# A change to a kernel

A Trainium2 kernel in raw Bass. Each change is traced through the code before it is run; then its result is given, and at the end why.

## The inputs

The reference program's inputs, by name, type and shape:

~~~text
L0_attn_x: float32 [16, 256, 128]
L0_attn_ln1_w: float32 [128]
L0_attn_ln1_b: float32 [128]
L0_attn_Wqk: float32 [32, 128]
L0_attn_bqk: float32 [32]
L0_attn_Wv: float32 [256, 128]
L0_attn_bv: float32 [256]
L0_attn_Wg: float32 [256, 128]
L0_attn_bg: float32 [256]
L0_attn_Wo: float32 [128, 256]
L0_attn_bo: float32 [128]
L0_attn_ln2_w: float32 [128]
L0_attn_ln2_b: float32 [128]
L0_attn_gamma: float32 [4, 32]
L0_attn_beta: float32 [4, 32]
L0_attn_pos_emb: float32 [65]
L0_ffn_Wr: float32 [128, 8]
L0_ffn_br: float32 [8]
L0_ffn_W1: float32 [8, 128, 512]
L0_ffn_b1: float32 [8, 512]
L0_ffn_g1: float32 [8, 512]
L0_ffn_be1: float32 [8, 512]
L0_ffn_W2: float32 [8, 512, 128]
L0_ffn_b2: float32 [8, 128]
L0_ffn_g2: float32 [8, 128]
L0_ffn_be2: float32 [8, 128]
L1_attn_Wd_q_w: float32 [128, 64]
L1_attn_Wd_q_b: float32 [64]
L1_attn_Wu_q_w: float32 [64, 128]
L1_attn_Wu_q_b: float32 [128]
L1_attn_Wq_r_w: float32 [64, 128]
L1_attn_Wq_r_b: float32 [128]
L1_attn_Wk_r_w: float32 [128, 128]
L1_attn_Wk_r_b: float32 [128]
L1_attn_Wd_kv_w: float32 [128, 64]
L1_attn_Wd_kv_b: float32 [64]
L1_attn_Wu_k_w: float32 [64, 128]
L1_attn_Wu_k_b: float32 [128]
L1_attn_Wu_v_w: float32 [64, 128]
L1_attn_Wu_v_b: float32 [128]
L1_attn_Wo_w: float32 [128, 128]
L1_attn_Wo_b: float32 [128]
L1_ffn_gate_w: float32 [8, 128]
L1_ffn_experts_gate_up: float32 [8, 352, 128]
L1_ffn_experts_down: float32 [8, 128, 176]
L1_ffn_shared_gate_w: float32 [352, 128]
L1_ffn_shared_up_w: float32 [352, 128]
L1_ffn_shared_down_w: float32 [128, 352]
L1_ffn_shared_expert_gate_w: float32 [1, 128]
~~~

## The kernel

This version passes the check below. Parts that the changes do not touch are left out, as marked.

~~~python
from collections import namedtuple
from contextlib import ExitStack
import numpy as np
import concourse.bass as bass
from concourse import mybir
F32 = mybir.dt.float32
F32R = mybir.dt.float32r
U32 = mybir.dt.uint32
I32 = mybir.dt.int32
ALU = mybir.AluOpType
ACT = mybir.ActivationFunctionType
AX = mybir.AxisListType
# ... lines 13 to 15 left out
TG = 4
# ... lines 17 to 19 left out
F = 512
# ... lines 21 to 27 left out
        self.sem, self.base = sem, 0
    def at(self, n):
        return n + self.base
# ... lines 31 to 33 left out
def begin(eng, p, phase):
# ... lines 35 to 37 left out
    if phase:
        eng.wait_ge(p.phase_end.sem, ENGINES * phase)
def end(eng, p):
    eng.drain().then_inc(p.phase_end.sem, 1)
class Space:
    def __init__(self, tensor, at=0):
        self.tensor, self.at = tensor, at
# ... lines 45 to 59 left out
def ln_stats(dve, p, g, n=TG):
    dve.wait_ge(p.ln_free.sem, p.ln_free.at(g))
    dve.sem_inc(p.dve_passed.sem, 1)
    for j in range(n):
        dve.bn_stats(p.ln_st[:, j, :], p.X[:, g * n + j, :]).then_inc(p.ln_stat.sem, 1)
    dve.wait_ge(p.ln_stat.sem, p.ln_stat.at(2 * n * g + n))
    dve.sem_inc(p.dve_passed.sem, 1)
    for j in range(n):
        dve.bn_aggr(p.ln_mv[:, j, :], p.ln_st[:, j, :]).then_inc(p.ln_stat.sem, 1)
# ... lines 69 to 119 left out
def router_top(dve, p, g, bank, n):
# ... lines 121 to 126 left out
    dve.sem_inc(p.dve_passed.sem, 1)
# ... lines 128 to 152 left out
TOP = 2
REGION = B * S + P
SLOT_TILES = TOP * NT + E
UNITS = SLOT_TILES // TG
# ... lines 157 to 174 left out
    pe.matmul(out, p.before, m, start=True, stop=False)
# ... lines 176 to 186 left out
def route_stats_dve(dve, p, g, par, first=False):
    if not first:
        dve.wait_ge(p.ln_free.sem, p.ln_free.at(g - 1))
    dve.sem_inc(p.dve_passed.sem, 1)
# ... lines 191 to 193 left out
    dve.sem_inc(p.dve_passed.sem, 1)
# ... lines 195 to 201 left out
def route_apply_dve(dve, p, g, par, xn, width, first=False):
    if not first:
        dve.wait_ge(p.sent[par].sem, p.sent[par].at(8 * TG * TOP * (g - par)))
# ... lines 205 to 209 left out
def route_top_dve(dve, p, g, n_log):
# ... lines 211 to 215 left out
    dve.sem_inc(p.dve_passed.sem, 1)
# ... lines 217 to 225 left out
    for k in range(TOP):
# ... lines 227 to 231 left out
def route_weights_dve(dve, p, g, over):
# ... lines 233 to 237 left out
    dve.scalar_tensor_tensor(out=p.weight[:, bass.ds(g * TG, TG), :], in0=p.rt_e[:, :, 0:TOP], scalar=0.5,
                             in1=p.rt_r[:].unsqueeze(2).to_broadcast([P, TG, TOP]),
                             op0=ALU.mult, op1=ALU.mult).then_inc(p.route_w.sem, 1)
def route_rows_dve(dve, p, g, par):
    tiles_g = bass.ds(g * TG, TG)
    dve.wait_ge(p.route_pos.sem, p.route_pos.at(g + 1))
    dve.tensor_tensor(p.rt_q[:], p.bk[5][:, 0:TG * E].rearrange("p (j e) -> p j e", e=E),
                      p.region0.unsqueeze(1).to_broadcast([P, TG, E]), ALU.add).then_inc(p.route_row.sem, 1)
    dve.tensor_reduce(p.rt_c[:], p.chosen[:].rearrange("p j e -> p e j"), AX.X, ALU.add).then_inc(p.route_cnt.sem, 1)
    dve.wait_ge(p.route_row.sem, p.route_row.at(4 * g + 1))
    dve.tensor_tensor(p.rt_t[:], p.sel[:, :, tiles_g, :], p.rt_q[:].unsqueeze(1).to_broadcast([P, TOP, TG, E]),
                      ALU.mult).then_inc(p.route_row.sem, 1)
    dve.wait_ge(p.route_row.sem, p.route_row.at(4 * g + 2))
    dve.tensor_reduce(p.row[:, :, tiles_g], p.rt_t[:], AX.X, ALU.add).then_inc(p.route_row.sem, 1)
    dve.wait_ge(p.route_row.sem, p.route_row.at(4 * g + 3))
    dve.sem_inc(p.dve_passed.sem, 1)
    dve.tensor_copy(p.send_row[:, par], p.row[:, :, tiles_g]).then_inc(p.route_row.sem, 1)
    dve.wait_ge(p.route_cnt.sem, p.route_cnt.at(2 * g + 1))
    dve.tensor_tensor(p.counts[:], p.counts[:], p.rt_c[:], ALU.add).then_inc(p.route_cnt.sem, 1)
def route_send_pool(pool, p, g, par, xn):
    pool.wait_ge(p.route_row.sem, p.route_row.at(4 * g + 4))
    pool.sem_inc(p.pool_passed.sem, 1)
    for k in range(TOP):
# ... lines 261 to 266 left out
def route_end_dve(dve, p):
    f, n = p.fin, [0]
    def done(ins):
# ... lines 270 to 274 left out
    done(dve.tensor_copy(p.en[:], p.bk[4][:, 0:E]))
    dve.wait_ge(f.sem, f.at(n[0]))
    done(dve.tensor_tensor(p.e_gt[:], p.en[:].unsqueeze(2).to_broadcast([P, E, NT]),
                           p.tile0[:, 0:NT].unsqueeze(1).to_broadcast([P, E, NT]), ALU.is_gt))
    done(dve.tensor_tensor(p.e_zero[:], p.en[:], p.region0, ALU.add))
    dve.wait_ge(f.sem, f.at(n[0]))
    done(dve.tensor_copy(p.zero_row[:], p.e_zero[:]))
    done(dve.tensor_reduce(p.e_nt[:], p.e_gt[:], AX.X, ALU.add))
    dve.wait_ge(f.sem, f.at(n[0]))
    done(dve.tensor_tensor(p.e_upto[:], p.upto8.rearrange("p (a b) -> p a b", b=E),
                           p.e_nt[:].unsqueeze(1).to_broadcast([P, E, E]), ALU.mult))
    done(dve.tensor_scalar(p.e_skip[:], p.e_nt[:], float(-P), float(REGION), ALU.mult, ALU.add))
    dve.wait_ge(f.sem, f.at(n[0]))
    done(dve.tensor_reduce(p.e_cum[:], p.e_upto[:], AX.X, ALU.add))
    dve.wait_ge(f.sem, f.at(n[0]))
    done(dve.tensor_tensor(p.t_ge, p.iota72.unsqueeze(2).to_broadcast([P, SLOT_TILES, E]),
                           by_tile(p.e_cum[:]), ALU.is_ge))
    done(dve.tensor_tensor(p.e_first[:], p.e_cum[:], p.e_nt[:], ALU.subtract))
    dve.wait_ge(f.sem, f.at(n[0]))
    done(dve.tensor_reduce(p.t_ex[:], p.t_ge, AX.X, ALU.add))
    done(dve.tensor_tensor(p.t_skip, p.t_ge, by_tile(p.e_skip[:]), ALU.mult))
    done(dve.scalar_tensor_tensor(out=p.e_move[:], in0=p.e_first[:], scalar=float(P), in1=p.region0,
                                  op0=ALU.mult, op1=ALU.subtract))
    dve.wait_ge(f.sem, f.at(n[0]))
    done(dve.tensor_scalar(p.t_exw[:, 1:1 + SLOT_TILES], p.t_ex[:], float(E - 1), None, ALU.min))
    done(dve.tensor_reduce(p.t_row[:], p.t_skip, AX.X, ALU.add))
    dve.wait_ge(f.sem, f.at(n[0]))
    done(dve.scalar_tensor_tensor(out=p.tile_row[:], in0=p.iota72, scalar=float(P), in1=p.t_row[:],
                                  op0=ALU.mult, op1=ALU.add))
    four = "p (u j) -> p u j"
    for a in range(2):
        done(dve.tensor_tensor(p.t_pack[:, a], p.t_exw[:, a * TG:a * TG + SLOT_TILES].rearrange(four, j=TG),
                               p.places[:, a * TG:(a + 1) * TG].unsqueeze(1).to_broadcast([P, UNITS, TG]), ALU.mult))
    dve.wait_ge(f.sem, f.at(n[0]))
    for a in range(2):
        done(dve.tensor_reduce(p.t_word[:, a], p.t_pack[:, a], AX.X, ALU.add))
    dve.wait_ge(f.sem, f.at(n[0]))
    done(dve.tensor_tensor(p.word[:], p.t_word[:, 0], p.t_word[:, 1], ALU.add))
    assert n[0] == NFIN
def combine_rows_dve(dve, p):
    c = p.comb_row
    dve.wait_ge(p.fin.sem, p.fin.at(NFIN))
    dve.tensor_tensor(p.c_move, p.sel[:].rearrange("p k t e -> p (k t) e"),
                      p.e_move[:].unsqueeze(1).to_broadcast([P, TOP * NT, E]), ALU.mult).then_inc(c.sem, 1)
    dve.wait_ge(c.sem, c.at(1))
    dve.tensor_reduce(p.c_row[:], p.c_move, AX.X, ALU.add).then_inc(c.sem, 1)
    dve.wait_ge(c.sem, c.at(2))
    dve.tensor_tensor(p.out_row[:].rearrange("p k t -> p (k t)"), p.row[:].rearrange("p k t -> p (k t)"), p.c_row[:],
                      ALU.add).then_inc(c.sem, 1)
def combine_rows_pool(pool, p, g):
    pool.wait_ge(p.comb.sem, p.comb.at(TOP * TG * g))
    pool.sem_inc(p.pool_passed.sem, 1)
    pool.tensor_copy(p.take_row[:], p.out_row[:, :, bass.ds(g * TG, TG)]).then_inc(p.comb_idx.sem, 1)
def combine_pool(pool, p, g, taken, k):
    pool.wait_ge(p.comb_idx.sem, p.comb_idx.at(g + 1))
    pool.sem_inc(p.pool_passed.sem, 1)
    for j in range(TG):
        pool.indirect_dma_start(taken[k][:, j * D:(j + 1) * D], None, p.ys,
                                bass.IndirectOffsetOnAxis(ap=p.take_row[:, k, j:j + 1], axis=0)).then_inc(p.got.sem, 16)
def combine_group_pool(pool, p, g, taken):
    combine_rows_pool(pool, p, g)
    for k in range(TOP):
        combine_pool(pool, p, g, taken, k)
def combine_begin_pool(pool, p, taken):
# ... lines 339 to 347 stand in the diff
            dve.scalar_tensor_tensor(out=x, in0=taken[k][:, j * D:(j + 1) * D], scalar=p.weight[:, bass.ds(g * TG + j, 1), k],
                                     in1=x, op0=ALU.mult, op1=ALU.add).then_inc(p.comb.sem, 1)
def zero_rows_sp(sp, p):
    sp.wait_ge(p.fin.sem, p.fin.at(4))
    rows = [sp.value_load(p.zero_row[0:1, e:e + 1], min_val=0, max_val=E * REGION) for e in range(E)]
    for par in range(2):
        sp.wait_ge(p.sent[par].sem, p.sent[par].at(8 * TOP * NT))
    for row in rows:
        sp.dma_start(p.xs[bass.ds(row, P), :], p.zeros[:]).then_inc(p.zeroed.sem, 16)
def tiles_load_sp(sp, p, k, par, first=False):
    rows = [sp.value_load(p.tile_row[0:1, bass.ds(k * TG + j, 1)], min_val=0, max_val=XS_ROWS - P) for j in range(TG)]
    if first:
        sp.wait_ge(p.zeroed.sem, p.zeroed.at(16 * E))
    else:
        sp.wait_ge(p.xt.sem, p.xt.at(k - 1))
    for j, row in enumerate(rows):
        sp.dma_start(p.slots[:, par, j, :], p.xs[bass.ds(row, P), :]).then_inc(p.loaded[par].sem, 16)
def tiles_store_sp(sp, p, k, par):
    sp.wait_ge(p.pl_u.sem, p.pl_u.at(NU * (k + 1)))
    sp.dma_start(p.ys.rearrange("(t p) d -> p t d", p=P)[:, bass.ds(k * TG, TG), :], p.yo[:, par])\
      .then_inc(p.ystored[par].sem, 16)
STORE_LAG = 6
def moe_sp(sp, p):
    zero_rows_sp(sp, p)
    sp.wait_ge(p.fin.sem, p.fin.at(NFIN))
    for k in range(STORE_LAG):
        tiles_load_sp(sp, p, k, k % 2, k < 2)
    with sp.Fori(STORE_LAG // 2, UNITS // 2) as i:
        for m in range(2):
            tiles_load_sp(sp, p, 2 * i + m, m)
            tiles_store_sp(sp, p, 2 * i + m - STORE_LAG, m)
    for k in range(UNITS - STORE_LAG, UNITS):
        tiles_store_sp(sp, p, k, k % 2)
NA, NB, NC = 8, 13, 4
NR, NGT, NU = 2, 2, 2 * TG
def expert_of(word, n):
    return (word >> (BITS * n)) & (E - 1)
def unit_word(eng, p, k):
    return eng.value_load(p.word[0:1, bass.ds(k, 1)], min_val=0, max_val=2 ** (BITS * (TG + 3)) - 1)
def unit_x_pe(pe, p, k, par):
    pe.wait_ge(p.loaded[par].sem, p.loaded[par].at(8 * TG * (k - par + 2)))
    pe.wait_ge(p.xld.sem, p.xld.at(k))
    for j in range(TG):
        ins = pe.transpose(p.bk[6][:, j * P:(j + 1) * P], p.slots[:, par, j, :], p.ident)
    ins.then_inc(p.xt.sem, 1)
def moe_t1(pe, p, k, par, e, j):
    if j == 0:
        pe.wait_ge(p.xld.sem, p.xld.at(k + 1))
    c = slice(j * P, (j + 1) * P)
    out = p.bk[j % 2][:]
    w = bass.ds(e * F, F)
    pe.matmul(out, p.xh[:, par, c], p.w1h[:, w], start=True, stop=False)
    pe.matmul(out, p.xh[:, par, c], p.w1l[:, w], start=False, stop=False)
    pe.matmul(out, p.xl[:, par, c], p.w1h[:, w], start=False, stop=True).then_inc(p.hid.sem, 1)
def moe_t2(pe, p, k, j, first):
    pe.wait_ge(p.act_r.sem, p.act_r.at(4 * k + j + 1))
    if not first or j >= 2:
        pe.wait_ge(p.act_t.sem, p.act_t.at(4 * k + j - 1))
    for c in range(FC):
        ins = pe.transpose(p.bk[2 + j % 2][:, c * P:(c + 1) * P], p.r[:, j, c * P:(c + 1) * P], p.ident)
    ins.then_inc(p.hidT.sem, 1)
def moe_t3(pe, p, k, e, par, j):
    pe.wait_ge(p.act_t.sem, p.act_t.at(4 * k + j + 1))
    for c in range(FC):
        ins = pe.matmul(p.bk[4 + par][:, j * P:(j + 1) * P], p.rT[:, j % 2, c * P:(c + 1) * P],
                        p.w2c[:, bass.ds((e * FC + c) * D, D)], start=(c == 0), stop=(c == FC - 1))
    ins.then_inc(p.outl.sem, 1)
def moe_pe_unit(pe, p, k, par, first=False, ahead=True, last=False):
    word = unit_word(pe, p, k)
    for j in range(TG):
        moe_t2(pe, p, k, j, first and par == 0)
        if j == 0 and not (first and par == 0):
            moe_t3(pe, p, k - 1, expert_of(word, 0), 1 - par, TG - 1)
        if j == 1 and not first:
            pe.wait_ge(p.dve_b.sem, p.dve_b.at(NB * (k - 2) + 4))
        if j >= 1:
            moe_t3(pe, p, k, expert_of(word, j), par, j - 1)
        if j < 2:
            moe_t1(pe, p, k, par, expert_of(word, j + 3), j + 2)
        elif not last:
            moe_t1(pe, p, k + 1, 1 - par, expert_of(word, j + 3), j - 2)
        if j == 0 and ahead:
            unit_x_pe(pe, p, k + 2, par)
    if last:
        moe_t3(pe, p, k, expert_of(word, TG), par, TG - 1)
def moe_experts_pe(pe, p):
# ... lines 434 to 436 left out
    word = unit_word(pe, p, 0)
    for j in range(2):
        moe_t1(pe, p, 0, 0, expert_of(word, j + 1), j)
    for k in range(2):
        moe_pe_unit(pe, p, k, k, first=True)
    with pe.Fori(1, UNITS // 2 - 1) as i:
        moe_pe_unit(pe, p, 2 * i, 0)
        moe_pe_unit(pe, p, 2 * i + 1, 1)
    moe_pe_unit(pe, p, UNITS - 2, 0, ahead=False)
    moe_pe_unit(pe, p, UNITS - 1, 1, ahead=False, last=True)
# ... lines 447 to 452 left out
def moe_act_unit(act, p, k, par, ahead=True, last=False):
# ... lines 454 to 464 left out
def moe_experts_act(act, p):
# ... lines 466 to 469 left out
    with act.Fori(0, UNITS // 2 - 1) as i:
        moe_act_unit(act, p, 2 * i, 0)
        moe_act_unit(act, p, 2 * i + 1, 1)
    moe_act_unit(act, p, UNITS - 2, 0, ahead=False)
    moe_act_unit(act, p, UNITS - 1, 1, ahead=False, last=True)
# ... lines 475 to 477 left out
def moe_a(dve, p, k, par):
# ... lines 479 to 482 left out
    dve.sem_inc(p.dve_passed.sem, 1)
    for j in range(TG):
        dve.bn_aggr(p.mv1[:, par, j, :], p.st1[:, par, j, :]).then_inc(p.dve_a.sem, 1)
def moe_b(dve, p, k, par, first=False):
    word = unit_word(dve, p, k)
    dve.wait_ge(p.outl.sem, p.outl.at(4 * k + 4))
    dve.wait_ge(p.pl_r.sem, p.pl_r.at(NR * k + 2))
    if not first:
        dve.wait_ge(p.pl_u.sem, p.pl_u.at(NU * (k - 1)))
    y = p.y[:, par]
    for j in range(TG):
        dve.scalar_tensor_tensor(out=y[:, j, :], in0=p.bk[4 + par][:, j * P:(j + 1) * P],
                                 scalar=p.rs1[:, par, j:j + 1], in1=p.c2b[:, bass.ds(expert_of(word, j + 1) * D, D)],
                                 op0=ALU.mult, op1=ALU.add).then_inc(p.dve_b.sem, 1)
    dve.wait_ge(p.dve_b.sem, p.dve_b.at(NB * k + 4))
    dve.tensor_scalar(flat(y), flat(y), 0.0, None, ALU.max).then_inc(p.dve_b.sem, 1)
    dve.wait_ge(p.dve_b.sem, p.dve_b.at(NB * k + 5))
    for j in range(TG):
        dve.bn_stats(p.st2[:, j, :], y[:, j, :]).then_inc(p.dve_b.sem, 1)
    dve.wait_ge(p.dve_b.sem, p.dve_b.at(NB * k + 9))
    dve.sem_inc(p.dve_passed.sem, 1)
    for j in range(TG):
        dve.bn_aggr(p.mv2[:, par, j, :], p.st2[:, j, :]).then_inc(p.dve_b.sem, 1)
def moe_c(dve, p, k, par):
    dve.wait_ge(p.pl_g.sem, p.pl_g.at(NGT * k + 2))
    y = p.y[:, par]
    for j in range(TG):
        dve.tensor_scalar(y[:, j, :], y[:, j, :], p.mv2[:, par, j, 0:1], p.rs2[:, par, j:j + 1],
                          ALU.subtract, ALU.mult).then_inc(p.dve_c.sem, 1)
def moe_dve_unit(dve, p, k, par, ahead=True):
    moe_a(dve, p, k, par)
    if ahead:
        unit_x_low(dve, p, k + 2, par)
    moe_c(dve, p, k - 2, par)
    moe_b(dve, p, k - 1, 1 - par)
def moe_experts_dve(dve, p):
    for k in range(2):
        unit_x_low(dve, p, k, k)
    combine_rows_dve(dve, p)
    moe_a(dve, p, 0, 0)
    unit_x_low(dve, p, 2, 0)
    moe_a(dve, p, 1, 1)
    unit_x_low(dve, p, 3, 1)
    moe_b(dve, p, 0, 0, first=True)
    moe_a(dve, p, 2, 0)
    unit_x_low(dve, p, 4, 0)
    moe_c(dve, p, 0, 0)
    moe_b(dve, p, 1, 1, first=True)
    moe_dve_unit(dve, p, 3, 1)
    with dve.Fori(2, UNITS // 2 - 1) as i:
        moe_dve_unit(dve, p, 2 * i, 0)
# ... lines 534 to 542 stand in the diff
    pool.wait_ge(p.pl_r.sem, p.pl_r.at(NR * k + 1))
    pool.tensor_tensor(p.rs1[:, par, :], p.ve1[:, par, :], p.neg_half[:, 0:TG], ALU.pow).then_inc(p.pl_r.sem, 1)
def moe_g(pool, p, k, par):
    pool.wait_ge(p.dve_b.sem, p.dve_b.at(NB * k + NB))
# ... lines 547 to 568 stand in the diff
    moe_r(pool, p, 1, 1)
    moe_g(pool, p, 0, 0)
    for k in range(2, 4):
        moe_pool_unit(pool, p, k, k % 2, first=True)
# ... lines 573 to 581 stand in the diff
        route_x_pe(pe, p, g + 1, 1 - par, p.xn, E)
    if weights:
        moe_last_row_pe(pe, p, g)
        moe_weights_pe(pe, p, g)
def moe_pe(pe, p, weights):
    route_x_pe(pe, p, 0, 0, p.xn, E)
    with pe.Fori(0, NG // 2 - 1) as i:
        moe_pe_group(pe, p, 2 * i, 0, weights)
        moe_pe_group(pe, p, 2 * i + 1, 1, weights)
    moe_pe_group(pe, p, NG - 2, 0, weights)
    moe_pe_group(pe, p, NG - 1, 1, weights, last=True)
    route_end_pe(pe, p)
    if weights:
        pe.wait_ge(p.wts.sem, p.wts.at(NWT * E))
    moe_experts_pe(pe, p)
def moe_act_group(act, p, g, weights, last=False):
    route_exp_act(act, p, g)
    if not last:
        route_x_act(act, p, g + 1)
    if weights:
        moe_weights_act(act, p, g)
def moe_act(act, p, weights):
    route_x_act(act, p, 0)
    moe_act_group(act, p, 0, weights)
    with act.Fori(1, NG - 1) as g:
        moe_act_group(act, p, g, weights)
    moe_act_group(act, p, NG - 1, weights, last=True)
# ... lines 609 to 617 stand in the diff
    if weights:
        moe_weights_dve(dve, p, g)
def moe_dve(dve, p, weights, prepare):
    dve.memset(p.counts[:], 0.0).then_inc(p.route_init.sem, 1)
    dve.wait_ge(p.route_init.sem, p.route_init.at(1))
    route_stats_dve(dve, p, 0, 0, True)
    if weights:
        moe_router_weights_dve(dve, p)
        dve.wait_ge(p.xload.sem, p.xload.at(16))
    route_stats_dve(dve, p, 1, 1, True)
    route_apply_dve(dve, p, 0, 0, p.xn, P - 1, True)
    moe_dve_group(dve, p, 0, 0, weights, first=True)
    moe_dve_group(dve, p, 1, 1, weights)
    with dve.Fori(1, NG // 2 - 1) as i:
        moe_dve_group(dve, p, 2 * i, 0, weights)
        moe_dve_group(dve, p, 2 * i + 1, 1, weights)
    moe_dve_group(dve, p, NG - 2, 0, weights, ahead=1)
    moe_dve_group(dve, p, NG - 1, 1, weights, ahead=0)
    if weights:
        c2b = p.c2b[:].rearrange("p (e d) -> p e d", d=D)
        dve.wait_ge(p.wcopy.sem, p.wcopy.at(3 * E))
        dve.tensor_tensor(c2b, c2b, p.c2s, ALU.add).then_inc(p.wshift.sem, 1)
        dve.wait_ge(p.wshift.sem, p.wshift.at(1))
    route_end_dve(dve, p)
    if prepare:
        sw_weights_dve(dve, p)
    moe_experts_dve(dve, p)
def moe_pool_group(pool, p, g, par, ahead=True):
    route_send_pool(pool, p, g, par, p.xn)
    if ahead:
        route_scale_pool(pool, p, g + 2, par)
def moe_pool(pool, p):
    for g in range(2):
        route_scale_pool(pool, p, g, g)
    with pool.Fori(0, NG // 2 - 1) as i:
        moe_pool_group(pool, p, 2 * i, 0)
        moe_pool_group(pool, p, 2 * i + 1, 1)
    moe_pool_group(pool, p, NG - 2, 0, ahead=False)
    moe_pool_group(pool, p, NG - 1, 1, ahead=False)
    pool.wait_ge(p.dma_norm.sem, p.dma_norm.at(32))
    moe_experts_pool(pool, p)
NWT = 4
def moe_router_weights_dve(dve, p):
    dve.scalar_tensor_tensor(out=p.wr_f, in0=p.wr_last, scalar=p.neg_but_last, in1=p.wr_f,
                             op0=ALU.mult, op1=ALU.add).then_inc(p.wrouter.sem, 1)
def moe_weights_dve(dve, p, e):
    s = p.wts
    f = bass.ds(e * F, F)
    chunks = "p (c d) -> p c d"
    if isinstance(e, int) and e == 0:
        dve.wait_ge(p.dma_first.sem, p.dma_first.at(16 * 2))
    elif isinstance(e, int) and e == 1:
# ... lines 670 to 681 left out
def moe_weights_act(act, p, e):
    s, f = p.wcopy, bass.ds(e * F, F)
    if isinstance(e, int) and e == 0:
# ... lines 685 to 696 left out
def moe_weights_pe(pe, p, e):
    pe.wait_ge(p.wts.sem, p.wts.at(NWT * e + 1))
    for c in range(FC):
        ins = pe.matmul(p.bk[0][:, 0:D], p.ones_f[:], p.w2c[:, bass.ds((e * FC + c) * D, D)],
                        start=(c == 0), stop=(c == FC - 1))
    ins.then_inc(p.wpe.sem, 1)
    pe.wait_ge(p.wcopy.sem, p.wcopy.at(3 * e + 1))
    for c in range(FC):
        ins = pe.matmul(p.bk[2][:, 0:D], p.be1s[:, c * P:(c + 1) * P], p.sc[:, bass.ds((e * FC + c) * D, D)],
                        start=(c == 0), stop=(c == FC - 1))
    ins.then_inc(p.wpe.sem, 1)
I1, SI = 176, 352
ROWS = E * I1 + SI
NCH = -(-ROWS // P)
HRING = 7
E1 = E + 1
PIECES = [(c, e) for c in range(NCH) for e in range(E1)
          if e * I1 < (c + 1) * P and c * P < (e * I1 + I1 if e < E else ROWS)]
FIRST = {e: min(c for c, x in PIECES if x == e) for e in range(E1)}
LAST = {e: max(c for c, x in PIECES if x == e) for e in range(E1)}
DBANK = [4, 5, 7]
def rows_of(c):
    return slice(c * P, min((c + 1) * P, ROWS))
def sw_gu(pe, p, g, c, par):
    n, rows = NCH * g + c, rows_of(c)
    m = rows.stop - rows.start
    for w_h, w_l, bank, done, freed in ((p.wgh, p.wgl, p.bk[c % 2], p.gt_rows, p.silu_d),
                                        (p.wuh, p.wul, p.bk[2 + c % 2], p.up_rows, p.hid_d)):
        if not isinstance(n, int) or n >= 2:
            pe.wait_ge(freed.sem, freed.at(n - 1))
        pe.matmul(bank[0:m, :], w_h[:, rows], p.xh[:, par, :], start=True, stop=False)
        pe.matmul(bank[0:m, :], w_l[:, rows], p.xh[:, par, :], start=False, stop=False)
        pe.matmul(bank[0:m, :], w_h[:, rows], p.xl[:, par, :], start=False, stop=True).then_inc(done.sem, 1)
def sw_down(pe, p, g, c):
    n, m = NCH * g + c, rows_of(c).stop - c * P
    pe.wait_ge(p.hid_d.sem, p.hid_d.at(n + 1))
    for q, (cc, e) in enumerate(PIECES):
        if cc != c:
            continue
        bank = p.bk[DBANK[e % 3]]
        if c == FIRST[e]:
            pe.wait_ge(p.exp_add.sem, p.exp_add.at(TG * (E1 * g + e - 2) if e >= 2 else TG * E1 * g))
        for j in range(TG):
            ins = pe.matmul(bank[:, j * P:(j + 1) * P], p.hT[0:m, c % HRING, j * P:(j + 1) * P],
                            p.wd[0:m, q * D:(q + 1) * D], start=(c == FIRST[e] and j == 0),
                            stop=(c == LAST[e]), skip_group_check=True)
        if c == LAST[e]:
            ins.then_inc(p.exp_d.sem, 1)
def sw_pe_group(pe, p, g, par, last):
# ... lines 746 to 755 stand in the diff
            sw_gu(pe, p, g + 1, c, 1 - par)
        sw_down(pe, p, g, NCH - 2 + c)
def sw_pe(pe, p):
    x_transpose(pe, p, 0, p.xf, p.bk[6])
    router_logits(pe, p, 0, 0, p.bk[6], p.wr1h[:], p.wr1l[:], NL)
    for c in range(2):
        sw_gu(pe, p, 0, c, 0)
    with pe.Fori(0, NG // 2 - 1) as i:
        sw_pe_group(pe, p, 2 * i, 0, False)
        sw_pe_group(pe, p, 2 * i + 1, 1, False)
    sw_pe_group(pe, p, NG - 2, 0, False)
    sw_pe_group(pe, p, NG - 1, 1, True)
def sw_silu(act, p, g, c):
    n, m = NCH * g + c, rows_of(c).stop - c * P
    act.wait_ge(p.gt_rows.sem, p.gt_rows.at(n + 1))
    if not isinstance(n, int) or n >= 2:
        act.wait_ge(p.hid_d.sem, p.hid_d.at(n - 1))
    act.activation(p.sg[0:m, c % 2, :], p.bk[c % 2][0:m, :], ACT.Silu).then_inc(p.silu_d.sem, 1)
def router_shared_exp(act, p, g):
    act.activation(p.rt_g[:], p.rt_l[:, :, E], ACT.Exp, scale=-1.0).then_inc(p.rtg.sem, 1)
# ... lines 776 to 784 stand in the diff
        for c in range(2):
            sw_silu(act, p, g + 1, c)
def sw_act(act, p):
    x_high(act, p, 0, 0, p.bk[6])
    router_exp(act, p, 0)
    router_shared_exp(act, p, 0)
    for c in range(2):
        sw_silu(act, p, 0, c)
    with act.Fori(0, NG // 2 - 1) as i:
        sw_act_group(act, p, 2 * i, 0, False)
        sw_act_group(act, p, 2 * i + 1, 1, False)
    sw_act_group(act, p, NG - 2, 0, False)
    sw_act_group(act, p, NG - 1, 1, True)
def router_shared_gate(dve, p, g, gate):
    dve.wait_ge(p.rtg.sem, p.rtg.at(g + 1))
    dve.tensor_scalar(p.rt_g[:], p.rt_g[:], 2.0, 2.0, ALU.mult, ALU.add).then_inc(p.rt3.sem, 1)
    dve.wait_ge(p.rt3.sem, p.rt3.at(2 * g + 1))
    dve.reciprocal(gate[:, :, E], p.rt_g[:]).then_inc(p.rt3.sem, 1)
def sw_product(dve, p, g, c):
    n, m = NCH * g + c, rows_of(c).stop - c * P
    dve.wait_ge(p.silu_d.sem, p.silu_d.at(n + 1))
    dve.wait_ge(p.up_rows.sem, p.up_rows.at(n + 1))
    dve.tensor_tensor(p.hT[0:m, c % HRING, :], p.sg[0:m, c % 2, :], p.bk[2 + c % 2][0:m, :], ALU.mult)\
       .then_inc(p.hid_d.sem, 1)
def sw_add(dve, p, g, e, par):
    n = E1 * g + e
    dve.wait_ge(p.exp_d.sem, p.exp_d.at(n + 1))
    dve.wait_ge(p.exp_add.sem, p.exp_add.at(TG * n))
    if e == 0:
        dve.wait_ge(p.rt2.sem, p.rt2.at(7 * g + 7))
        dve.wait_ge(p.rt3.sem, p.rt3.at(2 * g + 2))
    for j in range(TG):
        x = p.X[:, g * TG + j, :]
        dve.scalar_tensor_tensor(out=x, in0=p.bk[DBANK[e % 3]][:, j * P:(j + 1) * P],
                                 scalar=p.gate1[:, par, j, e:e + 1], in1=x, op0=ALU.mult, op1=ALU.add)\
           .then_inc(p.exp_add.sem, 1)
def sw_router(dve, p, g, par):
    router_top(dve, p, g, p.bk[6], NL)
# ... lines 823 to 840 stand in the diff
                sw_add(dve, p, g, e, par)
    for c in range(2):
        if not last:
            sw_product(dve, p, g + 1, c)
        for e in range(E1):
            if LAST[e] == NCH - 3 + c:
                sw_add(dve, p, g, e, par)
    sw_add(dve, p, g, E, par)
def sw_dve(dve, p, after):
    if after:
        combine_dve(dve, p, 0, p.sw_taken)
        dve.wait_ge(p.comb.sem, p.comb.at(TOP * TG))
    ln_stats(dve, p, 0)
    ln_apply(dve, p, 0, p.xf, P)
    x_low(dve, p, 0, 0, p.bk[6])
    sw_router(dve, p, 0, 0)
    for c in range(2):
        sw_product(dve, p, 0, c)
    with dve.Fori(0, NG // 2 - 1) as i:
        sw_dve_group(dve, p, 2 * i, 0, False, after)
        sw_dve_group(dve, p, 2 * i + 1, 1, False, after)
    sw_dve_group(dve, p, NG - 2, 0, False, after)
    sw_dve_group(dve, p, NG - 1, 1, True, after)
def sw_pool(pool, p, after):
    if after:
        combine_begin_pool(pool, p, p.sw_taken)
        with pool.Fori(0, NG - 1) as g:
            ln_scale(pool, p, g)
            combine_group_pool(pool, p, g + 1, p.sw_taken)
        ln_scale(pool, p, NG - 1)
    else:
        with pool.Fori(0, NG) as g:
            ln_scale(pool, p, g)
def sw_weights_dve(dve, p):
    dve.wait_ge(p.dma_sw.sem, p.dma_sw.at(48))
    s = p.wsw
    for w, h, l in ((p.sa[:, 0:ROWS], p.wgh, p.wgl), (p.sa[:, ROWS:2 * ROWS], p.wuh, p.wul),
                    (p.wr1_f[:], p.wr1h, p.wr1l)):
        dve.tensor_copy(h[:], w).then_inc(s.sem, 1)
    dve.wait_ge(s.sem, s.at(3))
    for w, h, l in ((p.sa[:, 0:ROWS], p.wgh, p.wgl), (p.sa[:, ROWS:2 * ROWS], p.wuh, p.wul),
                    (p.wr1_f[:], p.wr1h, p.wr1l)):
        dve.tensor_tensor(l[:], w, f32(h[:]), ALU.subtract).then_inc(s.sem, 1)
QK, H, GROUP, MAXREL = 32, 256, 64, 32
NB2 = 2
NQ = 2 * QK
def ga_project_pe(pe, p, b):
    pe.wait_ge(p.ga_xc.sem, p.ga_xc.at(b + 1))
    pe.wait_ge(p.ga_qk.sem, p.ga_qk.at(b))
# ... lines 890 to 894 left out
def ga_swap_pe(pe, p, b):
    pe.wait_ge(p.ga_hd.sem, p.ga_hd.at(2 * b + 2))
    pe.sem_inc(p.pe_passed.sem, 1)
# ... lines 898 to 915 left out
def ga_pe_element(pe, p, b, par, behind=True, last=False):
# ... lines 917 to 924 left out
    pe.sem_inc(p.pe_passed.sem, 1)
# ... lines 926 to 969 left out
def ga_silu_act(act, p, b, par):
# ... lines 971 to 973 left out
    if not isinstance(b, int) or b >= 1:
# ... lines 975 to 981 left out
def ga_act_element(act, p, b, par, behind=True, last=False):
# ... lines 983 to 1020 left out
def ga_moments_dve(dve, p, b):
# ... lines 1022 to 1029 left out
    dve.sem_inc(p.dve_passed.sem, 1)
# ... lines 1031 to 1044 left out
def ga_dve_element(dve, p, b, par, behind=2, last=False, more=True, group=None):
# ... lines 1046 to 1057 left out
    if group is not None:
        combine_dve(dve, p, group, p.ga_taken)
        dve.wait_ge(p.comb.sem, p.comb.at(TOP * TG * (group + 1)))
    if more:
        ln_stats(dve, p, b + 2, NB2)
# ... lines 1063 to 1072 left out
def ga_dve_pair(dve, p, i, first=False, last=False):
    ga_dve_element(dve, p, 2 * i, 0, behind=0 if first else 2, more=not last, group=None if last else i + 1)
    ga_dve_element(dve, p, 2 * i + 1, 1, behind=1 if first else 2, last=last, more=not last)
def ga_dve(dve, p):
    combine_dve(dve, p, 0, p.ga_taken)
    dve.wait_ge(p.comb.sem, p.comb.at(TOP * TG))
    ln_stats(dve, p, 0, NB2)
    ln_apply(dve, p, 0, p.xn[:, 0], P - 1, NB2, True)
    ln_stats(dve, p, 1, NB2)
# ... lines 1082 to 1085 left out
    ga_dve_pair(dve, p, 0, first=True)
# ... lines 1087 to 1099 left out
def ga_pool_pair(pool, p, i, first=False, ahead=True, more=True):
    if ahead:
        combine_rows_pool(pool, p, i + 2)
    for k in range(TOP):
# ... lines 1104 to 1107 left out
        if not (first and k == 0):
            ga_out_pool(pool, p, 2 * i + k - 1)
def ga_pool(pool, p):
# ... lines 1111 to 1114 left out
    ga_pool_pair(pool, p, 0, first=True)
# ... lines 1116 to 1232 left out
def at_out_turn_pe(pe, p, b):
    if not isinstance(b, int) or b >= 1:
# ... lines 1235 to 1250 left out
def at_pe_element(pe, p, b, par, behind=True, ahead=2):
# ... lines 1252 to 1325 left out
    for which, c in ((0, HD), (1, 2 * HD)):
# ... lines 1327 to 1348 left out
def at_act_element(act, p, b, par, behind=True, ahead=2):
# ... lines 1350 to 1427 left out
    for which, c in ((0, 2 * HD), (1, HD)):
# ... lines 1429 to 1467 left out
def at_dve_element(dve, p, b, par, behind=True, ahead=2, stats=True):
# ... lines 1469 to 1475 left out
    if stats:
        ln_stats(dve, p, b + 3, NB2)
# ... lines 1478 to 1482 left out
        at_searches_dve(dve, p, b + 1, range(2, NH))
    if ahead >= 2:
        at_project_dve(dve, p, b + 2, par)
def at_dve(dve, p):
    dve.wait_ge(p.at_init.sem, p.at_init.at(5))
    for b in range(2):
        ln_stats(dve, p, b, NB2)
        ln_apply(dve, p, b, p.xn[:, 0], P - 1, NB2)
    ln_stats(dve, p, 2, NB2)
    at_project_dve(dve, p, 0, 0)
    at_parts_dve(dve, p, 0)
    at_searches_dve(dve, p, 0, range(NH))
    at_project_dve(dve, p, 1, 1)
    at_dve_element(dve, p, 0, 0, behind=False)
    at_dve_element(dve, p, 1, 1)
    with dve.Fori(1, B // 2 - 2) as i:
        at_dve_element(dve, p, 2 * i, 0)
        at_dve_element(dve, p, 2 * i + 1, 1)
    at_dve_element(dve, p, B - 4, 0)
    at_dve_element(dve, p, B - 3, 1, stats=False)
    at_dve_element(dve, p, B - 2, 0, ahead=1, stats=False)
    at_dve_element(dve, p, B - 1, 1, ahead=0, stats=False)
    at_norm_dve(dve, p, B - 1)
    at_bias_dve(dve, p, B - 1)
    at_out_dve(dve, p, B - 1)
def at_pool(pool, p):
    sk = p.at_sk_r.rearrange("p w t h r -> p (w t h) r")
    pool.tensor_copy(sk, p.zeros[:, 0:HR].unsqueeze(1).to_broadcast(list(sk.shape))).then_inc(p.at_init.sem, 1)
    pool.memset(p.at_v[:], 0.0).then_inc(p.at_init.sem, 1)
    pool.wait_ge(p.at_init.sem, p.at_init.at(2))
    ones = p.at_sk_r[:, 1].rearrange("p t h r -> p (t h) r")[:, :, NPROD:NPROD + 2]
    pool.tensor_copy(ones, p.ones_1[:, 0:ones.shape[1] * 2].rearrange("p (h r) -> p h r", r=2)).then_inc(p.at_init.sem, 1)
    for par in range(2):
        pool.memset(p.at_v[:, par, :, :, HD], 1.0).then_inc(p.at_init.sem, 1)
    with pool.Fori(0, B) as b:
        ln_scale(pool, p, b, NB2)
def at_weights_dve(dve, p):
    dve.wait_ge(p.dma_at.sem, p.dma_at.at(p.nat))
    dve.scalar_tensor_tensor(out=p.at_w, in0=p.at_last, scalar=p.neg_but_last, in1=p.at_w,
                             op0=ALU.mult, op1=ALU.add).then_inc(p.atw.sem, 1)
ENGINES = 4
_PREP = dict(ln_free=NG, ln_stat=2 * NT, ln_rs=2 * NG, xt=NG, xhd=NG, xld=NG, lg=NG, rt1=10 * NG, rt2=7 * NG, rte=NG)
_ROUTE = dict(ln_free=NG, ln_stat=2 * NT, ln_rs=2 * NG, route_init=1, route_xt=NG, route_xc=NG, route_lg=NG,
              route_top=10 * NG, route_e=NG, route_sel=3 * NG, route_pos=NG, route_cnt=2 * NG, route_row=4 * NG,
              route_w=3 * NG, sent_even=8 * TOP * NT, sent_odd=8 * TOP * NT, route_n=1, fin=NFIN, zeroed=16 * E,
              loaded_even=8 * SLOT_TILES, loaded_odd=8 * SLOT_TILES, ystored_even=8 * UNITS, ystored_odd=8 * UNITS,
              comb_row=3,
              xt=UNITS, xhd=UNITS, xld=UNITS)
_COMB = dict(comb_idx=NG, got=16 * TOP * NT, comb=TOP * NT)
USES = {
    "moe": dict(_ROUTE, act_r=4 * UNITS, act_t=4 * UNITS, hid=4 * UNITS, hidT=4 * UNITS, outl=4 * UNITS,
                dve_a=NA * UNITS, dve_b=NB * UNITS, dve_c=NC * UNITS, pl_r=NR * UNITS, pl_g=NGT * UNITS,
                pl_u=NU * UNITS),
    "gau": dict(_COMB, ln_free=B, ln_stat=2 * NT, ln_rs=6 * B, xt=B, ln_both=B, ga_xc=B, ga_qk=B, ga_qkp=B, ga_vg=2 * B,
                ga_vgp=2 * B, ga_hd=2 * B, ga_sw=B, ga_rp=3 * B, ga_lk=B, ga_lkp=B, ga_scp=B, ga_at=2 * B, ga_kv=B,
                ga_kvp=B, ga_o=B, ga_op=B, ga_ot=B, ga_otp=B, ga_y=5 * B, ga_wop=B, ga_rs=2 * B, ga_yn=NB2 * B, ga_px=B, ga_x=NB2 * B),
    "mla": dict(ln_free=B, ln_stat=2 * NT, ln_rs=2 * B, xt=B, at_xc=B, at_ctp=B, at_ct=B, at_krp=B, at_kr=B,
                at_prp=2 * B, at_q=NS1 * B, at_hc=2 * B, at_ktp=2 * B, at_kt=2 * B, at_qtp=2 * B, at_qt=2 * B,
                at_s1=NH * B, at_mx=NH * B, at_nm=4 * B, at_q2p=2 * B, at_q2=2 * B, at_s2=NH * B, at_ex=NH * B,
                at_av=NH * B, at_op=2 * B, at_otp=B, at_on=4 * B, at_tp=B, at_ot=B, at_wp=B, at_x1=B, at_x=B,
                at_init=5),
    "swiglu": dict(_PREP, **_COMB, gt_rows=NCH * NG, up_rows=NCH * NG, silu_d=NCH * NG, hid_d=NCH * NG, exp_d=E1 * NG,
                   exp_add=TG * E1 * NG, rtg=NG, rt3=2 * NG),
}
PHASES = ["moe", "gau", "moe", "swiglu", "mla", "swiglu"]
LOADS = ["xload0", "xload", "dma_tables", "dma_first", "dma_rest", "dma_norm", "dma_sw", "dma_ga", "dma_at"]
ONCE = ["const", "tail0", "wrouter", "wts", "wcopy", "wlast", "wshift", "wpe", "wsw", "gab", "gaw", "atw", "phase_end", "stored",
        "pe_passed", "dve_passed", "pool_passed"]
NW = NQ + 2 * H
TABLES = dict(ident=P, before=P, iota8=E, region0=E, tile0=NT, upto8=E * E, iota72=SLOT_TILES, places=2 * TG,
              neg_but_last=1, wr_f=E, wr_last=E, g1=E * FC, be1=E * FC)
TENSORS = {
    "X": ([P, NT, D], F32),
    "w1h": ([P, E * F], F32R), "w1l": ([P, E * F], F32R), "w2c": ([P, E * F], F32),
    "sa": ([P, E * F], F32), "sb_": ([P, E * F], F32), "sc": ([P, E * F], F32),
    "c2b": ([P, E * D], F32), "g2b": ([P, E * D], F32),
    "be2b": ([P, E * D], F32),
    "tables": ([P, sum(TABLES.values())], F32), "ones_f": ([P, P], F32), "ones_1": ([P, P], F32),
    "neg_half": ([P, 8], F32), "eps8": ([P, 8], F32), "zeros": ([P, D], F32),
    "ln_st": ([P, TG, 6], F32), "ln_mv": ([P, TG, 2], F32), "ln_ve": ([P, TG], F32), "ln_r": ([P, TG], F32),
    "ln_r2": ([P, TG], F32), "route_st": ([P, 2, TG, 6], F32),
    "route_mv": ([P, 2, TG, 2], F32), "route_ve": ([P, 2, TG], F32), "route_r": ([P, 2, TG], F32), "xn": ([P, 2, TG, D], F32), "xf": ([P, TG, D], F32),
    "xh": ([P, 2, W], F32R), "xl": ([P, 2, W], F32R),
    "rt_l": ([P, TG, NL], F32), "rt_m": ([P, TG, 8], F32), "rt_i": ([P, TG, 8], U32), "rt_d": ([P, TG, E], F32),
    "rt_e": ([P, TG, E], F32), "rt_s0": ([P, TG, E], F32), "rt_s1": ([P, TG, E], F32), "rt_z": ([P, TG], F32),
    "rt_r": ([P, TG], F32), "rt_g": ([P, TG], F32),
    "rt_q": ([P, TG, E], F32), "rt_c": ([P, E], F32), "rt_t": ([P, TOP, TG, E], F32), "chosen": ([P, TG, E], F32),
    "counts": ([P, E], F32), "sel": ([P, TOP, NT, E], F32), "row": ([P, TOP, NT], F32), "weight": ([P, NT, TOP], F32),
    "send_row": ([P, 2, TOP, TG], U32), "take_row": ([P, TOP, TG], U32), "out_row": ([P, TOP, NT], U32),
    "en": ([P, E], F32), "e_gt": ([P, E, NT], F32), "e_zero": ([P, E], F32), "e_nt": ([P, E], F32),
    "e_upto": ([P, E, E], F32), "e_skip": ([P, E], F32), "e_cum": ([P, E], F32), "e_first": ([P, E], F32),
    "e_move": ([P, E], F32), "zero_row": ([P, E], I32),
    "t_ex": ([P, SLOT_TILES], F32), "t_exw": ([P, SLOT_TILES + 2 * TG], F32),
    "t_row": ([P, SLOT_TILES], F32), "tile_row": ([P, SLOT_TILES], I32), "t_pack": ([P, 2, UNITS, TG], F32),
    "t_word": ([P, 2, UNITS], F32), "word": ([P, UNITS], I32),
    "c_row": ([P, TOP * NT], F32),
    "gate1": ([P, 2, TG, E1], F32),
    "st1": ([P, 2, TG, 6], F32), "mv1": ([P, 2, TG, 2], F32), "rs1": ([P, 2, TG], F32), "ve1": ([P, 2, TG], F32),
    "st2": ([P, TG, 6], F32), "mv2": ([P, 2, TG, 2], F32), "ve2": ([P, TG], F32), "rs2": ([P, 2, TG], F32),
    "wgh": ([P, ROWS], F32R), "wgl": ([P, ROWS], F32R), "wuh": ([P, ROWS], F32R), "wul": ([P, ROWS], F32R),
    "wd": ([P, len(PIECES) * D], F32), "wr1_f": ([P, NL], F32), "wr1h": ([P, NL], F32R), "wr1l": ([P, NL], F32R),
    "ga_w": ([P, NW], F32), "ga_last": ([P, NW], F32), "ga_ln_w": ([P, 2], F32), "ga_ln_b": ([P, P], F32),
    "ga_brow": ([1, NW], F32), "e_last": ([1, P], F32), "ga_gb": ([NQ, 4], F32), "ga_cos": ([NQ, S], F32),
    "ga_sin": ([NQ, S], F32), "ga_perm": ([NQ, NQ], F32), "ga_wo": ([P, 2 * D], F32), "ga_bo": ([P, D], F32),
    "ga_w2": ([P, D], F32), "ga_b2": ([P, D], F32), "ga_bias": ([P, P], F32), "ga_mask": ([P, P], F32),
# ... lines 1588 to 1590 left out
def work_space(t):
    at = Space(t.tables)
    w = {n: at.take(P, cols) for n, cols in TABLES.items()}
    at = Space(t.sb_)
    w.update(r=at.take(P, TG, F), rT=at.take(P, 2, F), y=at.take(P, 2, TG, D))
    at = Space(t.sc)
    w.update(yo=at.take(P, 2, TG, D), slots=at.take(P, 2, TG, D), t_ge=at.take(P, SLOT_TILES, E),
             t_skip=at.take(P, SLOT_TILES, E), c_move=at.take(P, TOP * NT, E), xT=flat(t.xf[:]), be1s=t.wd[:, 0:F], w1_last=t.sb_[0:1, :],
             c2s=t.sc[:].rearrange("p (e f) -> p e f", f=F)[:, :, 0:D],
             ga_taken=(flat(t.xf[:]), t.sel[:].rearrange("p k t e -> p (k t e)")))
    at = Space(t.sb_, 2 * W)
    w.update(sw_taken=(at.take(P, W), at.take(P, W)))
    w.update(hT=Space(t.sc).take(P, HRING, W), sg=Space(t.sb_).take(P, 2, W))
    at = Space(t.sb_)
    w.update(ga_xa=at.take(P, S), ga_q=at.take(NQ, S), ga_h=at.take(NQ, 2, S), ga_r1=at.take(NQ, 2, S),
             ga_r2=at.take(NQ, 2, S), ga_r=at.take(NQ, 2, 2, S), ga_k=at.take(P, P), ga_s=at.take(NQ, H))
    at = Space(t.sc)
    w.update(ga_v=at.take(P, 2, NB2, 2 * H), ga_a1=at.take(P, NB2, P), ga_a=at.take(P, NB2, P),
             ga_g=at.take(P, NB2, H), ga_t=at.take(P, 4 * P))
    at = Space(t.sa, 2 * ROWS)
    w.update(ga_yy=at.take(P, NB2, D), ga_z=at.take(P, NB2, D), ga_st=at.take(P, NB2, 6), ga_mv=at.take(P, NB2, 2),
             ga_ve=at.take(P, NB2), ga_sc=at.take(P, NB2))
    at = Space(t.w2c)
    w.update(at_w=at.take(P, 2 * P), at_last=at.take(P, 2 * P), at_u=at.take(P, 2 * D), at_b=at.take(P, 4 * D),
             at_wo=at.take(P, D), at_bo=at.take(P, D), at_cos=at.take(P, S), at_sin=at.take(P, 2, S // 2))
    at = Space(t.w1h)
    w.update(at_qT=at.take(P, NHQ, S), at_qT2=at.take(P, NHQ, S), at_sk_r=at.take(P, 2, NB2, NH, HR))
    w.update(at_sk=w["at_sk_r"].bitcast(F32))
    at = Space(t.sa)
    w.update(at_e=at.take(P, 4, NB2 * S))
    at = Space(t.sb_)
    w.update(at_v=at.take(P, 2, NB2, NH, HR), at_xa=at.take(P, S), at_c=at.take(P, S), at_r=at.take(P, 2, NB2, D),
             at_s=at.take(P, 2, NB2, D), at_t1=at.take(P, 2, NB2, D))
    at = Space(t.sc)
# ... lines 1625 to 1631 left out
def build(nc, io, phases=PHASES):
    with ExitStack() as ctx:
# ... lines 1634 to 1646 left out
        pairs = {n: (tally[n + "_even"], tally[n + "_odd"]) for n in ("sent", "loaded", "ystored")}
# ... lines 1648 to 1652 left out
        def _(sp):
            sp.dma_start(p.tables[:], io["tables"]).then_inc(p.dma_tables.sem, 16)
            sp.dma_start(p.w1_last, io["w1_last"]).then_inc(p.dma_tables.sem, 16)
            first, rest = slice(0, F), slice(F, E * F)
            for c, sem in ((first, p.dma_first), (rest, p.dma_rest)):
# ... lines 1658 to 1809 left out
    ga, be = f["gamma"], f["beta"]
# ... lines 1811 to 1863 left out
~~~

## The check

Each version is built for the chip and then run in the instruction-level simulator with its race detector on. The run must end, and the outputs must be finite and agree with the reference within bounds. A version can fail by a data race, a semaphore race, a deadlock, NaN or inf, wrong values, a read of memory that it has not written, or a refusal by the build. The simulator fills memory that was never written with NaN and refuses most reads of bytes that still belong to an earlier tile.

## Change 1, to the kernel above

~~~diff
--- before.py
+++ after.py
@@ -339,9 +339,9 @@
     for par in range(2):
         pool.wait_ge(p.ystored[par].sem, p.ystored[par].at(0))
     combine_group_pool(pool, p, 0, taken)
-def combine_dve(dve, p, g, taken):
+def combine_dve(dve, p, g, taken, ks=range(TOP)):
     dve.wait_ge(p.got.sem, p.got.at(16 * TOP * TG * (g + 1)))
-    for k in range(TOP):
+    for k in ks:
         dve.wait_ge(p.comb.sem, p.comb.at(TG * (TOP * g + k)))
         for j in range(TG):
             x = p.X[:, g * TG + j, :]
@@ -534,9 +534,10 @@
         moe_dve_unit(dve, p, 2 * i + 1, 1)
     moe_dve_unit(dve, p, UNITS - 2, 0, ahead=False)
     moe_dve_unit(dve, p, UNITS - 1, 1, ahead=False)
+    moe_b(dve, p, UNITS - 1, 1)
     moe_c(dve, p, UNITS - 2, 0)
-    moe_b(dve, p, UNITS - 1, 1)
     moe_c(dve, p, UNITS - 1, 1)
+    moe_u(dve, p, UNITS - 1, 1, p.dve_passed)
 def moe_r(pool, p, k, par):
     pool.wait_ge(p.dve_a.sem, p.dve_a.at(NA * k + NA))
     pool.tensor_tensor(p.ve1[:, par, :], p.mv1[:, par, :, 1], p.eps8[:, 0:TG], ALU.add).then_inc(p.pl_r.sem, 1)
@@ -547,22 +548,22 @@
     pool.tensor_tensor(p.ve2[:], p.mv2[:, par, :, 1], p.eps8[:, 0:TG], ALU.add).then_inc(p.pl_g.sem, 1)
     pool.wait_ge(p.pl_g.sem, p.pl_g.at(NGT * k + 1))
     pool.tensor_tensor(p.rs2[:, par, :], p.ve2[:], p.neg_half[:, 0:TG], ALU.pow).then_inc(p.pl_g.sem, 1)
-def moe_u(pool, p, k, par, first=False):
-    word = unit_word(pool, p, k)
-    pool.wait_ge(p.dve_c.sem, p.dve_c.at(NC * k + NC))
+def moe_u(eng, p, k, par, passed, first=False):
+    word = unit_word(eng, p, k)
+    eng.wait_ge(p.dve_c.sem, p.dve_c.at(NC * k + NC))
     if not first:
-        pool.wait_ge(p.ystored[par].sem, p.ystored[par].at(8 * (k - par)))
+        eng.wait_ge(p.ystored[par].sem, p.ystored[par].at(8 * (k - par)))
     for n, table in enumerate((p.g2b, p.be2b)):
         if n:
-            pool.wait_ge(p.pl_u.sem, p.pl_u.at(NU * k + TG))
-        pool.sem_inc(p.pool_passed.sem, 1)
+            eng.wait_ge(p.pl_u.sem, p.pl_u.at(NU * k + TG))
+        eng.sem_inc(passed.sem, 1)
         for j in range(TG):
-            pool.tensor_tensor(p.yo[:, par, j, :], (p.yo if n else p.y)[:, par, j, :],
+            eng.tensor_tensor(p.yo[:, par, j, :], (p.yo if n else p.y)[:, par, j, :],
                                table[:, bass.ds(expert_of(word, j + 1) * D, D)], ALU.add if n else ALU.mult)\
                 .then_inc(p.pl_u.sem, 1)
 def moe_pool_unit(pool, p, k, par, first=False):
     moe_r(pool, p, k, par)
-    moe_u(pool, p, k - 2, par, first)
+    moe_u(pool, p, k - 2, par, p.pool_passed, first)
     moe_g(pool, p, k - 1, 1 - par)
 def moe_experts_pool(pool, p):
     moe_r(pool, p, 0, 0)
@@ -573,9 +574,9 @@
     with pool.Fori(2, UNITS // 2) as i:
         moe_pool_unit(pool, p, 2 * i, 0)
         moe_pool_unit(pool, p, 2 * i + 1, 1)
-    moe_u(pool, p, UNITS - 2, 0)
+    pool.wait_ge(p.pl_g.sem, p.pl_g.at(NGT * (UNITS - 1)))
     moe_g(pool, p, UNITS - 1, 1)
-    moe_u(pool, p, UNITS - 1, 1)
+    moe_u(pool, p, UNITS - 2, 0, p.pool_passed)
 def moe_pe_group(pe, p, g, par, weights, last=False):
     route_rank_pe(pe, p, g)
     if not last:
@@ -609,9 +610,12 @@
     moe_experts_act(act, p)
 def moe_dve_group(dve, p, g, par, weights, first=False, ahead=2):
     route_top_dve(dve, p, g, E)
+    if not weights:
+        route_rows_dve(dve, p, g, par)
     if ahead >= 1:
         route_apply_dve(dve, p, g + 1, 1 - par, p.xn, P - 1, first)
-    route_rows_dve(dve, p, g, par)
+    if weights:
+        route_rows_dve(dve, p, g, par)
     if ahead >= 2:
         route_stats_dve(dve, p, g + 2, par)
     route_weights_dve(dve, p, g, TOP)
@@ -746,10 +750,10 @@
     for c in range(2, NCH):
         sw_gu(pe, p, g, c, par)
         sw_down(pe, p, g, c - 2)
-        if c == 3 and not last:
+        if c == 7 and not last:
             pe.wait_ge(p.rt2.sem, p.rt2.at(7 * g + 7))
             x_transpose(pe, p, g + 1, p.xf, p.bk[6])
-        if c == 7 and not last:
+        if c == 10 and not last:
             router_logits(pe, p, g + 1, 1 - par, p.bk[6], p.wr1h[:], p.wr1l[:], NL)
     for c in range(2):
         if not last:
@@ -776,9 +780,9 @@
 def sw_act_group(act, p, g, par, last):
     for c in range(2, NCH):
         sw_silu(act, p, g, c)
-        if c == 5 and not last:
+        if c == 8 and not last:
             x_high(act, p, g + 1, 1 - par, p.bk[6])
-        if c == 10 and not last:
+        if c == 12 and not last:
             router_exp(act, p, g + 1)
             router_shared_exp(act, p, g + 1)
     if not last:
@@ -823,18 +827,19 @@
     router_gate(dve, p, g, p.gate1[:, par], False)
     router_shared_gate(dve, p, g, p.gate1[:, par])
 def sw_dve_group(dve, p, g, par, last, after):
-    if not last and after:
-        combine_dve(dve, p, g + 1, p.sw_taken)
-        dve.wait_ge(p.comb.sem, p.comb.at(TOP * TG * (g + 2)))
-    if not last:
-        ln_stats(dve, p, g + 1)
     for c in range(2, NCH):
         sw_product(dve, p, g, c)
-        if c == 2 and not last:
+        if c < 2 + TOP and not last and after:
+            combine_dve(dve, p, g + 1, p.sw_taken, (c - 2,))
+        if c == 2 + TOP and not last:
+            if after:
+                dve.wait_ge(p.comb.sem, p.comb.at(TOP * TG * (g + 2)))
+            ln_stats(dve, p, g + 1)
+        if c == 6 and not last:
             ln_apply(dve, p, g + 1, p.xf, P)
-        if c == 6 and not last:
+        if c == 9 and not last:
             x_low(dve, p, g + 1, 1 - par, p.bk[6])
-        if c == 10 and not last:
+        if c == 12 and not last:
             sw_router(dve, p, g + 1, 1 - par)
         for e in range(E1):
             if LAST[e] == c - 3:
~~~

### Trace

1. The diff, in order.
- `combine_dve` gains `ks`; semaphores `got` and `comb`, buffer `X`.
- `moe_experts_dve` tail: `moe_b(UNITS-1)` moves ahead of `moe_c(UNITS-2)`, and a DVE call of `moe_u(UNITS-1)` is added; `y`, `yo`, `st2`, `mv2`, `pl_u`, `ystored`.
- `moe_u` takes an engine and a `passed` semaphore.
- `moe_experts_pool` tail: a `pl_g` wait, `moe_g(UNITS-1)`, then `moe_u(UNITS-2)`; the Pool call for UNITS-1 goes.
- `moe_dve_group`: without weights, `route_rows_dve` precedes `route_apply_dve`.
- swiglu: the places of transpose, logits, `x_high`, exp, combine, statistics, apply, `x_low` and router move; bank 6, `xf`, `X`.

2. Sizes. `iota72` has SLOT_TILES columns and the expert constants fit SLOT_TILES = 72, so UNITS = 18. NU = 8, NB = 13, NC = 4, NGT = 2. The last units are 16 (par 0) and 17 (par 1).

3. `combine_dve`. The default `ks=range(TOP)` keeps old callers. With `(0,)` and then `(1,)`, each call waits for `got` at 16·2·4·(g+1) and `comb` at 4·(2g+k). The k = 1 call waits for the four k = 0 increments, so its read of `X` follows their write. The count per group stays 8.

4. DVE operands of the new `moe_u`. `y`, `yo`, `g2b`, `be2b` are fp32 SBUF tensors on all 128 partitions, so start quadrants agree. `unit_word` already runs on DVE in `moe_b`. ADD and MULT by `tensor_tensor` are legal there. The build has nothing evident to refuse.

5. DVE tail order: `moe_b(17)`, `moe_c(16)`, `moe_c(17)`, `moe_u(17)`. Could `moe_b(17)` overwrite live data? It writes `y[:,1]`, whose last reader is `moe_u(15)`; its wait `p.pl_u.at(NU * (k - 1))` is 128, the end of unit 15. It writes `mv2[:,1]`, last read by `moe_g(15)` and `moe_c(15)`; `moe_c(15)` waited for `pl_g` at 32, and the `pl_u` 128 that `moe_b(17)` waits for comes from Pool's `moe_u(15)`, which had waited for `dve_c` at 64. `st2` is rewritten only after `moe_b(17)`'s own wait for `dve_b` at 225, which covers its reader, the `bn_aggr` of `moe_b(16)`. `moe_c(16)` uses par 0. This closes.

6. Pool tail: `pool.wait_ge(p.pl_g.sem, p.pl_g.at(NGT * (UNITS - 1)))` is 34, the end of `moe_g(16)`, which orders the single `ve2` buffer. `moe_g(17)` writes `rs2[:,1]`, last read by `moe_c(15)`; Pool's `moe_u(15)` waited for `dve_c` at 64 before that. It waits for `dve_b` at 13·17+13 = 234, which `moe_b(17)` supplies before DVE asks for anything from it. No cycle: `moe_b(17)` needs `outl` 72, `pl_r` 36 and `pl_u` 128, all supplied earlier on Pool and by PE.

7. Who increments `pl_u` now? Pool's `moe_u(16)` adds 8, intended 128 to 136. DVE's `moe_u(17)` adds 8, intended 136 to 144. Both use `.then_inc(p.pl_u.sem, 1)`. In the passing code one engine issued both.
Question: does anything make DVE's first increment follow Pool's eighth?
DVE's waits before its first multiply are:
- `eng.wait_ge(p.dve_c.sem, p.dve_c.at(NC * k + NC))`, value 72, its own `moe_c(17)`;
- `eng.wait_ge(p.ystored[par].sem, p.ystored[par].at(8 * (k - par)))`, par 1, value 128, the eight odd stores up to unit 15; that last store waits in `tiles_store_sp` for `pl_u` at 8·16 = 128.
Earlier, `moe_c(17)` waits for `pl_g` at 36, the end of `moe_g(17)`. Pool issues `moe_u(16)` after `moe_g(17)`, so that wait says nothing about it. `moe_b(17)` asks only for `pl_u` 128. None names 136.
`if n:` gates the `pl_u` wait to the second pass, so the first pass has none.

8. The values by hand. Once `moe_g(17)` ends, Pool needs `dve_c` 68 and `ystored` even at 8·16 = 128 (stores 0 to 14), then multiplies. DVE does four `moe_c(17)` instructions and starts its multiplies. Both streams can begin with `pl_u` at 128.
Pool's second pass waits for `p.pl_u.at(NU * k + TG)` = 132. Two Pool multiplies and two DVE multiplies give 132 just as well, so different increments can meet this wait.
SP's store of unit 16 waits for `NU * (k + 1)` = 136. Four Pool and four DVE multiplies give 136 with none of Pool's four additions done; the DMA can then read `yo[:,0]` while Pool is still writing it.
DVE's own wait at 140 does need Pool's eight plus its own four, since DVE cannot pass four by itself. It orders only the second pass, after the damage to 132 and 136.

9. Could the `ystored` waits separate the two by accident? Even 128 belongs to store 14 and odd 128 to store 15, and SP issues 14 before 15. The Trainium skill's DMA page says completion is not FIFO per issuing engine. Neither direction makes DVE wait for Pool's unit 16. If store 15 were last, DVE would start later, but that is timing and no ordering.

10. Data side of DVE's own writes: `yo[:,1]` was read by store 15, covered by odd 128. `y[:,1]` is its own, covered by `dve_c` 72. These are clean; only the shared counter fails.

11. `moe_dve_group` without weights. `route_rows_dve(g)` waits for `route_pos` g+1, which PE raises in `route_rank_pe(g)`, ahead of `route_x_pe(g+1)` in `moe_pe_group`. The body of `route_rank_pe` is left out; the printed order shows no cycle. It concerns only the second moe phase.

12. swiglu, NCH = 14. PE transposes at c = 7, ACT `x_high` after silu 8, DVE apply at c = 6 and `x_low` at c = 9, PE logits at c = 10, exp and router at c = 12. `sw_product(9)` needs only gate and up rows 9. Each producer comes no later than its consumer in chunk order, and statistics at c = 4 follow combines at 2 and 3. In the loop group the `comb` wait is 8(g+2), and the calls there supply groups 0 to g+1, exactly that count. No fault shows; the helpers' bodies are partly left out.

13. Weighing. The first phase in `PHASES` is moe, so the tail of step 7 is met before the later regions. The unordered pair on `pl_u` exists on every schedule in the happens-before sense, since no wait joins the first pass of DVE's unit 17 to Pool's unit 16. A data race on `yo[:,0]` at SP's store is its consequence, ranked second. Wrong values would need an unlucky timing. The expected report is a semaphore race on `pl_u`.

Verdict before the run: it fails with a semaphore race (chance of passing: 4 in 100).

### Result

The version failed with a semaphore race.

~~~text
SemaphoreRace: Pool (I-2072) waits for semaphore $205 pl_u >= 132, which can be met by Pool (I-2027) (incremented it to 129), Pool (I-2038) (incremented it to 130), Pool (I-2049) (incremented it to 131), Pool (I-2060) (incremented it to 132) and also by Pool (I-2027) (incremented it to 129), Pool (I-2038) (incremented it to 130), Pool (I-2049) (incremented it to 131), DVE (I-6388) (incremented it to 133): on hardware the wait may pass after either.
~~~

## Trying a fix

Steps 7 and 8 found this fault. Pool I-2072, `moe_u(16)`'s second pass, waits for `pl_u` 132. Pool I-2027, I-2038, I-2049 and I-2060 supply 129 to 132; DVE I-6388, printed with 133, is `moe_u(17)`'s increment, able to replace the fourth because DVE never waits for 136.

~~~diff
--- before.py
+++ after.py
@@ -538,4 +538,5 @@
     moe_c(dve, p, UNITS - 2, 0)
     moe_c(dve, p, UNITS - 1, 1)
+    dve.wait_ge(p.pl_u.sem, p.pl_u.at(NU * (UNITS - 1)))
     moe_u(dve, p, UNITS - 1, 1, p.dve_passed)
 def moe_r(pool, p, k, par):
~~~

At 136 all eight Pool increments of unit 16 are in, so DVE's eight come after those counted by Pool's 132 and SP's 136; the totals stay 140 and 144. Pool's unit 16 needs only `dve_c` 68, from `moe_c(16)` ahead of the new wait, and even stores up to 14, so no cycle closes. The remaining risk is a second fault in the moved swiglu or routing steps, whose helpers are partly left out; their printed order looks sound. Chance of passing: 88 in 100.

The patched version passed the check.

The pass confirms that the new wait removes the ambiguous count and brings no deadlock; the patched version was not run on a chip. It cures the fault, but gives up overlap: DVE's unit 17 now follows Pool's unit 16. The forecast's "needs only `dve_c` 68" is too narrow: `moe_g(pool, p, UNITS - 1, 1)` stands ahead and needs `dve_b` 234, which `moe_b(17)` supplies before the new wait.

## Why change 1 failed

The deciding rule is settled from the tools' source: for a wait for at least a count, an increment that it did not count is safe when it is ordered after the wait or after the increments that the wait counted. Before the change Pool issued both units, so queue order protected these lines.

A chip could be harmed (not run). SP's store of unit 16 waits for 136, which four Pool and four DVE multiplies also give, so `yo[:, 0]` could be stored before Pool's additions. The printed code alone allows this.

The trace in hindsight. The forecast of the trace was right; steps 7 and 8 decided it. The other recounts agree: 34, 36, 72, 136, 140 and 234. One side remark is false: step 12 says that `sw_product(9)` needs only gate and up rows 9. `sw_product` waits for `silu_d`, and ACT runs silu 9 after `x_high(g + 1)`, so product 9 also needs that `x_high`. This does not touch the verdict.

Step 2 took 72 from the name `iota72`; the reported 132 fits UNITS = 18. Step 11 rested on the unseen body of `route_rank_pe` and guessed which phase has no weights. Step 12 rested on unseen helpers. The patched version keeps those edits and settles them for the checker only.

The second fault named, the early store of `yo[:, 0]`, is closed in the patched version, where DVE raises `pl_u` only after it has reached 136. The failing run did not report it.

To carry over. When one unit's work moves to another engine but keeps incrementing the old counter, check every wait on that counter, including the other units' internal waits and the stores, for sums that the two engines' increments can reach together.
